# A change to a kernel

A Trainium2 kernel in raw Bass. Each change is traced through the code before it is run; then its result is given, and at the end why.

## The inputs

From the reference program:

~~~python
kernel_name = 'mk_sandwich_d1_jaxref_r8_f4ca7e'
~~~

The reference program's inputs, by name, type and shape:

~~~text
L0_attn_x: float32 [8, 512, 128]
L0_attn_w_q: float32 [16, 64, 128]
L0_attn_w_k: float32 [16, 64, 128]
L0_attn_w_v: float32 [16, 64, 128]
L0_attn_w_o: float32 [1024, 128]
L0_ffn_wqkv: float32 [2, 128, 1536]
L0_ffn_q_scale: float32 [2, 64]
L0_ffn_k_scale: float32 [2, 64]
L0_ffn_wo: float32 [2, 512, 128]
L0_ffn_ln_g: float32 [2, 128]
L0_ffn_ln_b: float32 [2, 128]
L0_ffn_w1: float32 [2, 128, 682]
L0_ffn_b1: float32 [2, 682]
L0_ffn_w2: float32 [2, 341, 128]
L0_ffn_b2: float32 [2, 128]
~~~

## The kernel

This version passes the check below. Parts that the changes do not touch are left out, as marked.

~~~python
from contextlib import ExitStack
import numpy as np
import concourse.bass as bass
from concourse import mybir
F32 = mybir.dt.float32
F32R = mybir.dt.float32r
F16 = mybir.dt.float16
BF16 = mybir.dt.bfloat16
ALU = mybir.AluOpType
ACT = mybir.ActivationFunctionType
AX = mybir.AxisListType
P = 128
BATCH, T, C = 8, 512, 128
NT = T // P
H, DK = 16, 64
PAIRS = H // 2
DEPTH = 2
LH, LD = 8, 64
LPAIRS = LH // 2
INNER = LH * LD
WINDOW = 64
HID = int(C * 4 * 2 / 3)
HC = [(0, 128), (128, 128), (256, HID - 256)]
EPS = 1e-5
MASKED = -1e30
SW = [P * (j + 1) for j in range(NT)]
SO = [sum(SW[:j]) for j in range(NT)]
SCORES = sum(SW)
TG = [[(0, 0), (0, 1), (1, 1), (0, 2)], [(1, 2), (2, 2), (0, 3), (1, 3)], [(2, 3), (3, 3)]]
TG_NEEDS = [max(j for _, j in blks) for blks in TG]
TO = {blk: 512 * g + P * n for g, blks in enumerate(TG) for n, blk in enumerate(blks)}
POOL_STEPS = 5
class Signal:
    def __init__(self, nc, ctx, name, per, credit=0, over=0):
        self.sem, self.per, self.credit, self.over = ctx.enter_context(nc.semaphore(name)), per, credit, over
    def at(self, it, n):
        if isinstance(it, tuple):
            l, b = it
            return l * (BATCH * self.per + self.over) + b * self.per + (n + self.credit)
        return it * self.per + (n + self.credit)
class Steps:
    def __init__(self, eng, raised):
        self.eng, self.raised, self.n, self.it = eng, raised, 0, 0
    def start(self, it):
        self.it, self.n = it, 0
    def did(self, ins):
        ins.then_inc(self.raised.sem, 1)
        self.n += 1
    def settle(self):
        self.eng.wait_ge(self.raised.sem, self.raised.at(self.it, self.n))
    def end(self):
        assert self.n == self.raised.per, (self.n, self.raised.per)
def sandwich(nc, x, w_q, w_k, w_v, w_o, wqkv, q_scale, k_scale, wo, ln_g, ln_b, w1, b1, w2, b2,
             ident_c, causal_c, band_c, rope_cos_c, rope_sin_c, out):
    ctx = ExitStack()
    with ctx:
        def sb(name, shape, dt=F32):
            return ctx.enter_context(nc.sbuf_tensor(name, shape, dt))
        def sem(name):
            return ctx.enter_context(nc.semaphore(name))
        def sig(name, per, credit=0, over=0):
            return Signal(nc, ctx, name, per, credit, over)
        bank = [ctx.enter_context(nc.psum_tensor(f"bank{i}", [P, 512], F32)) for i in range(6)]
        wide = ctx.enter_context(nc.psum_tensor("wide", [P, 1024], F32))
        ypart = bank[3]
        x1 = sb("x1", [P, (BATCH + 1) * NT, C])
        xf = sb("xf", [P, (BATCH + 2) * NT, C])
        ident = sb("ident", [P, P])
# ... lines 69 to 76 left out
        mh = [big[0][:, H * C * n:H * C * (n + 1)].rearrange("p (h c) -> p h c", h=H) for n in range(2)]
        wv = [big[1][:, H * DK * n:H * DK * (n + 1)] for n in range(2)]
        wog = [big[1][:, 1024 * (2 + n):1024 * (3 + n)].rearrange("p (g c) -> p g c", g=PAIRS) for n in range(2)]
# ... lines 80 to 92 left out
        xn = sb("xn", [P, NT, C])
        xt = [sb(f"xt_{s}", [P, T], F32R) for s in ("hi", "lo")]
        mid = [sb(f"mid{n}", [P, 2048], F32R) for n in range(2)]
        zt = [mid[0][:, 1024 * n:1024 * n + 1024].rearrange("p (a t) -> p a t", a=2) for n in range(2)]
        negmax = sb("negmax", [P, 2, NT])
        rsum = sb("rsum", [P, 2, 2, NT])
        rinv = sb("rinv", [P, 2, NT])
        yt = [mid[1][:, T * n:T * n + T] for n in range(2)]
        work = sb("work", [P, 4 * SCORES])
        prob = work[:, 0:2 * SCORES].rearrange("p (a n) -> p a n", a=2)
        pt = [work[:, (2 + n) * SCORES:(3 + n) * SCORES].bitcast(F16).rearrange("p (a n) -> p a n", a=2)
              for n in range(2)]
        vv = [sb(f"v_{s}", [P, NT, H * DK], F16) for s in ("hi", "lo")]
        ysb = sb("ysb", [P, 2, NT, 2, DK])
        tail = sb("tail", [P, T])
# ... lines 108 to 131 left out
        pre_pe, pre_act, pre_dve, pre_pool = sem("pre_pe"), sem("pre_act"), sem("pre_dve"), sem("pre_pool")
        lay_pe, lay_act, lay_dve = sem("lay_pe"), sem("lay_act"), sem("lay_dve")
        n_step = sig("n_step", 2 * NT)
        a_step = sig("a_step", 2 * NT * 2 + NT + PAIRS + 1)
        a_left = sig("a_left", NT, NT)
        xh_ready, xt_ps, xt_hi, xt_lo = sig("xh_ready", NT), sig("xt_ps", 1), sig("xt_hi", 1), sig("xt_lo", 1)
        v_ps, v_hi, v_lo = sig("v_ps", 8), sig("v_hi", 8), sig("v_lo", 8)
        z_ps, z_hi, z_lo = sig("z_ps", H), sig("z_hi", H), sig("z_lo", H)
        s_ps, s_max, s_exp = sig("scores_ps", H * NT), sig("scores_max", H * NT), sig("probs_ready", H * NT, H * NT)
        pt_ps, pt_hi, pt_lo = sig("pt_ps", 3 * H), sig("pt_hi", 3 * H), sig("pt_lo", 3 * H, 3 * H)
        y_ps, y_norm = sig("y_ps", PAIRS), sig("y_norm", PAIRS, PAIRS)
        yt_ps, yt_hi, yt_lo = sig("yt_ps", PAIRS), sig("yt_hi", PAIRS), sig("yt_lo", PAIRS)
        a_ps, a_sb, a_back = sig("a_ps", 1), sig("a_sb", 1), sig("a_back", 1)
        r_step = sig("r_step", 2 * NT, over=7)
# ... lines 146 to 168 left out
        a_root = sig("a_var", 2), sig("a_rstd", 2)
        c_root = sig("c_var", 1, over=2), sig("c_rstd", 1, over=2)
        d_root = sig("d_var", 1), sig("d_rstd", 1)
        def hold(eng, semaphore, value):
            eng.wait_ge(semaphore, value)
            eng.sem_inc(held, 1)
        def barrier(eng, n):
            eng.drain().then_inc(phase, 1)
            hold(eng, phase, n * 5)
        def variance(dve, steps, src, root):
            for j in range(NT):
                steps.did(dve.bn_stats(stats[:, j, :], src(j)))
            hold(dve, steps.raised.sem, steps.raised.at(steps.it, steps.n))
            for j in range(NT):
                steps.did(dve.bn_aggr(mv[:, j, :], stats[:, j, :]))
            steps.settle()
            dve.tensor_scalar(vare[:, :], mv[:, :, 1], EPS, None, ALU.add).then_inc(root[0].sem, 1)
        def normed(dve, steps, src, root, it, k, dst, last):
            dve.wait_ge(root[1].sem, root[1].at(it, k + 1))
            for j in range(NT):
                ins = dve.tensor_scalar(dst(j), src(j), mv[:, j, 0:1], rstd[:, j:j + 1],
                                        ALU.subtract, ALU.mult)
                if last is None:
                    steps.did(ins)
                else:
                    ins.then_inc(last.sem, 1)
        def layer_norm(dve, steps, src, root, it, k, dst, last):
            variance(dve, steps, src, root)
            normed(dve, steps, src, root, it, k, dst, last)
        def inverse_root(pool, root, it, k):
            pool.wait_ge(root[0].sem, root[0].at(it, k + 1))
            pool.tensor_tensor(rstd[:, :], vare[:, :], mhalf[:, 0:NT], ALU.pow).then_inc(root[1].sem, 1)
        def three(pe, acc, left, right, start=True, stop=True):
            pe.matmul(acc, left[0], right[0], start=start, stop=False)
            pe.matmul(acc, left[0], right[1], start=False, stop=False)
            return pe.matmul(acc, left[1], right[0], start=False, stop=stop)
        def slot_free(n):
            return (0, -1, 1)[n]
        def cut(pair, f):
            return [f(t) for t in pair]
        block = ctx.enter_context(nc.Block())
        raw_q = stage[0:DK, 0:H * C].rearrange("d (h c) -> d h c", h=H)
        raw_k = stage[0:DK, H * C:2 * H * C].rearrange("d (h c) -> d h c", h=H)
        raw_v = sq[:, :].rearrange("p (g c) -> p g c", g=PAIRS)
# ... lines 213 to 219 left out
        def _(sp):
            sp.dma_start(ident[:, :], ident_c).then_inc(s_const, 16)
            sp.dma_start(raw_q, w_q.rearrange("h d c -> d h c")).then_inc(s_weights, 16)
            sp.dma_start(raw_k, w_k.rearrange("h d c -> d h c")).then_inc(s_weights, 16)
# ... lines 224 to 226 left out
            sp.dma_start(raw_band, band_c).then_inc(s_const, 16)
            sp.dma_start(x1[:, 0:BATCH * NT, :], x.rearrange("b (j p) c -> p (b j) c", p=P)).then_inc(s_x, 16)
            sp.dma_start(rope[:, 0, :, :, :], rope_cos_c.rearrange("(j p) a d -> p j a d", p=P)).then_inc(s_const, 16)
            sp.dma_start(rope[:, 1, :, :, :], rope_sin_c.rearrange("(j p) a d -> p j a d", p=P)).then_inc(s_const, 16)
# ... lines 231 to 233 left out
                def layer(w, pattern="o a b -> (o a) b", **kw):
                    return w[bass.ds(l, 1)].rearrange(pattern, **kw)
# ... lines 236 to 326 left out
                def c_copy(it, b, d):
                    hold(pool, chn.sem, chn.at(it, NT * d))
                    pool.tensor_copy(hs[:, :, 0:C // 2], xf[:, bass.ds((b + d) * NT, NT), 0:C // 2]).then_inc(chs.sem, 1)
# ... lines 330 to 349 left out
        def _(act):
            def copy(dst, src):
                return act.activation(dst, src, ACT.Copy)
            act.wait_ge(s_const, 80)
            act.wait_ge(s_weights, 64)
            copy(ident16[:, :], ident[:, :]).then_inc(pre_act, 1)
            copy(causal[:, :], raw_causal).then_inc(pre_act, 1)
            copy(band[:, :, :].rearrange("p a n -> p (a n)"), raw_band).then_inc(pre_act, 1)
            copy(wog[0][:, :, :], raw_o).then_inc(pre_act, 1)
            for n in range(4):
                act.wait_ge(pre_pe, n + 1)
                act.activation(mh[0][:, 4 * n:4 * n + 4, :].rearrange("p h c -> p (h c)"), bank[n][:, :],
                               ACT.Copy, scale=DK ** -0.5).then_inc(pre_act, 1)
            for n in range(2):
                act.wait_ge(pre_pe, n + 5)
                copy(wv[0][:, 512 * n:512 * n + 512], bank[4 + n][:, :]).then_inc(pre_act, 1)
            barrier(act, 1)
            def a_exp(b, h, j):
                n = h * NT + j
                act.wait_ge(s_max.sem, s_max.at(b, n + 1))
                act.activation(prob[:, h % 2, SO[j]:SO[j] + SW[j]], bank[n % 3][:, 0:SW[j]], ACT.Exp,
                               bias=negmax[:, h % 2, j:j + 1],
                               accum_out=rsum[:, h // 2 % 2, h % 2, j:j + 1]).then_inc(s_exp.sem, 1)
            def a_pt(b, h, g):
                n = 3 * h + g
                w = P * len(TG[g])
                act.wait_ge(pt_ps.sem, pt_ps.at(b, n + 1))
                copy(pt[0][:, h % 2, 512 * g:512 * g + w], bank[3 + n % 2][:, 0:w]).then_inc(pt_hi.sem, 1)
            def a_z(b, h):
                act.wait_ge(z_ps.sem, z_ps.at(b, h + 1))
                copy(zt[0][:, h % 2, :], bank[5][:, :]).then_inc(z_hi.sem, 1)
            def a_yt(b, p):
                act.wait_ge(yt_ps.sem, yt_ps.at(b, p + 1))
                copy(yt[0][:, :], bank[5][:, :]).then_inc(yt_hi.sem, 1)
            def a_xt(b):
                act.wait_ge(xt_ps.sem, xt_ps.at(b, 1))
                copy(xt[0][:, :], bank[5][:, :]).then_inc(xt_hi.sem, 1)
            def a_v(b, groups):
                for g in groups:
                    act.wait_ge(v_ps.sem, v_ps.at(b, g + 1))
                    copy(vv[0][:, g // 2, 512 * (g % 2):512 * (g % 2) + 512], bank[g % 3][:, :]).then_inc(v_hi.sem, 1)
            act.sem_inc(s_exp.sem, s_exp.credit)
            a_xt(0)
            a_v(0, range(8))
            a_z(0, 0)
            with act.Fori(0, BATCH) as b:
                for h in range(H):
                    if h:
                        a_pt(b, h - 1, 0)
                        a_pt(b, h - 1, 1)
                    a_exp(b, h, 0)
                    if h + 1 < H:
                        a_z(b, h + 1)
                    a_exp(b, h, 1)
                    if h:
                        a_pt(b, h - 1, 2)
                    a_exp(b, h, 2)
                    a_exp(b, h, 3)
                    if h >= 4 and h % 2 == 0:
                        a_yt(b, (h - 4) // 2)
                a_pt(b, H - 1, 0)
                a_pt(b, H - 1, 1)
                a_xt(b + 1)
                a_pt(b, H - 1, 2)
                a_yt(b, PAIRS - 2)
                a_v(b + 1, range(4))
                a_yt(b, PAIRS - 1)
                a_v(b + 1, range(4, 8))
                act.wait_ge(a_ps.sem, a_ps.at(b, 1))
                copy(tail[:, :], wide[:, 512:1024]).then_inc(a_sb.sem, 1)
                a_z(b + 1, 0)
            barrier(act, 2)
            def b_exp(it, j, p):
                q = j * LPAIRS + p
                act.wait_ge(bmax.sem, bmax.at(it, q + 1))
                m0 = 1 if j % NT == 0 else 0
                w = LD * (3 - m0)
                for e in range(2):
                    act.activation(lprob[:, q % 2, m0:3, e, :],
                                   bank[q % 2][:, e * w:(e + 1) * w].rearrange("p (m n) -> p m n", n=LD), ACT.Exp,
                                   bias=lneg[:, q % 4, e:e + 1],
                                   accum_out=lsum[:, j % 2, 2 * p + e:2 * p + e + 1]).then_inc(bexp.sem, 1)
# ... lines 432 to 458 left out
            def b_ot(it, j):
                act.wait_ge(bot_ps.sem, bot_ps.at(it, j + 1))
                copy(ot[0][:, :, P * j:P * j + P], bank[5][:, :].rearrange("p (c n) -> p c n", c=LPAIRS)).then_inc(bot_hi.sem, 1)
# ... lines 462 to 511 left out
                def c_xt(it, d):
                    act.wait_ge(ct_ps.sem, ct_ps.at(it, d + 1))
                    copy(xt[0][:, :], bank[5][:, :]).then_inc(ct_hi.sem, 1)
# ... lines 515 to 541 left out
        def _(dve):
            dve.wait_ge(s_const, 80)
            dve.wait_ge(s_weights, 64)
            dve.wait_ge(pre_act, 4)
            dve.tensor_tensor(wog[1][:, :, :], raw_o, wog[0][:, :, :].bitcast(F32), ALU.subtract).then_inc(pre_dve, 1)
            for n in range(4):
                dve.wait_ge(pre_act, n + 5)
# ... lines 549 to 556 left out
            barrier(dve, 1)
            def low(dst, full, high):
                return dve.tensor_tensor(dst, full, high.bitcast(F32) if high.dtype == F32R else high, ALU.subtract)
            def a_max(b, h, j):
                n = h * NT + j
                dve.wait_ge(s_ps.sem, s_ps.at(b, n + 1))
                dve.tensor_reduce(negmax[:, h % 2, j:j + 1], bank[n % 3][:, 0:SW[j]], AX.X, ALU.max,
                                  negate=True).then_inc(s_max.sem, 1)
            def a_pt(b, h, g):
                n = 3 * h + g
                w = P * len(TG[g])
                dve.wait_ge(pt_hi.sem, pt_hi.at(b, n + 1))
                low(pt[1][:, h % 2, 512 * g:512 * g + w], bank[3 + n % 2][:, 0:w],
                    pt[0][:, h % 2, 512 * g:512 * g + w]).then_inc(pt_lo.sem, 1)
            def a_z(b, h):
                dve.wait_ge(z_hi.sem, z_hi.at(b, h + 1))
                low(zt[1][:, h % 2, :], bank[5][:, :], zt[0][:, h % 2, :]).then_inc(z_lo.sem, 1)
            def a_norm(b, p, steps):
                dve.wait_ge(y_ps.sem, y_ps.at(b, p + 1))
                steps.did(dve.reciprocal(rinv[:, :, :], rsum[:, p % 2, :, :]))
                steps.settle()
                dve.tensor_tensor(ysb[:, p % 2, :, :, :].rearrange("p j e n -> p e j n"),
                                  wide[:, 0:512].rearrange("p (e j n) -> p e j n", e=2, j=NT),
                                  rinv[:, :, :, None].to_broadcast([P, 2, NT, DK]), ALU.mult).then_inc(y_norm.sem, 1)
            def a_yt(b, p):
                dve.wait_ge(yt_hi.sem, yt_hi.at(b, p + 1))
                low(yt[1][:, :], bank[5][:, :], yt[0][:, :]).then_inc(yt_lo.sem, 1)
            dve.sem_inc(pt_lo.sem, pt_lo.credit)
            dve.sem_inc(y_norm.sem, y_norm.credit)
            def a_xt(b):
                dve.wait_ge(xt_hi.sem, xt_hi.at(b, 1))
                low(xt[1][:, :], bank[5][:, :], xt[0][:, :]).then_inc(xt_lo.sem, 1)
            def a_v(b, groups):
                for g in groups:
                    dve.wait_ge(v_hi.sem, v_hi.at(b, g + 1))
                    v = [t[:, g // 2, 512 * (g % 2):512 * (g % 2) + 512] for t in vv]
                    low(v[1], bank[g % 3][:, :], v[0]).then_inc(v_lo.sem, 1)
            def ahead(b):
                nsteps = Steps(dve, n_step)
                nsteps.start(b)
                layer_norm(dve, nsteps, lambda j: x1[:, bass.ds(b * NT + j, 1), :].rearrange("p o c -> p (o c)"),
                           n_root, b, 0, lambda j: xh[:, j, :], xh_ready)
                nsteps.end()
            dve.sem_inc(a_left.sem, a_left.credit)
            steps = Steps(dve, a_step)
            ahead(0)
            a_xt(0)
            a_v(0, range(8))
            a_z(0, 0)
            with dve.Fori(0, BATCH) as b:
                steps.start(b)
                here = bass.ds(b * NT, NT)
                def tile_of(t):
                    return lambda j: t[:, bass.ds(b * NT + j, 1), :].rearrange("p o c -> p (o c)")
                def at_step(h):
                    if h and h <= H:
                        a_pt(b, h - 1, 0)
                    if h < H:
                        a_max(b, h, 0)
                    if h and h <= H:
                        a_pt(b, h - 1, 1)
                    if h < H:
                        a_max(b, h, 1)
                    if h + 1 < H:
                        a_z(b, h + 1)
                    if h == H:
                        a_xt(b + 1)
                    if h < H:
                        a_max(b, h, 2)
                    if h and h <= H:
                        a_pt(b, h - 1, 2)
                    if h < H:
                        a_max(b, h, 3)
                    if h >= 4 and h % 2 == 0:
                        a_yt(b, (h - 4) // 2)
                    if h >= 3 and h % 2:
                        a_norm(b, (h - 3) // 2, steps)
                    if h == H // 2:
                        ahead(b + 1)
                for h in range(H + 2):
                    at_step(h)
                a_v(b + 1, range(4))
                a_yt(b, PAIRS - 1)
                a_v(b + 1, range(4, 8))
                a_z(b + 1, 0)
                hold(dve, a_back.sem, a_back.at(b, 1))
                back = bank[5][:, :].rearrange("p (j c) -> p j c", j=NT)
                layer_norm(dve, steps, lambda j: back[:, j, :], a_root, b, 0, lambda j: xn[:, j, :], a_left)
                dve.wait_ge(a_left.sem, a_left.at(b, NT))
                steps.did(dve.tensor_tensor(x1[:, here, :], x1[:, here, :], xn[:, :, :], ALU.add))
                hold(dve, steps.raised.sem, steps.raised.at(steps.it, steps.n))
                layer_norm(dve, steps, tile_of(x1), a_root, b, 1, tile_of(xf), None)
                steps.settle()
                steps.end()
            barrier(dve, 2)
            half = LD // 2
            def b_rot(it, j, part):
                src = wide[:, :].rearrange("p (a h d) -> p a h d", a=2, h=LH)
                ra = rot_a[:, :].rearrange("p (a h d) -> p a h d", a=2, h=LH)
                rb = rot_b[:, :].rearrange("p (a h d) -> p a h d", a=2, h=LH)
                def table(f, lo, hi):
                    return ropes[:, f, j % NT, :, None, lo:hi].to_broadcast([P, 2, LH, hi - lo])
                if part == 0:
                    dve.wait_ge(bsq.sem, bsq.at(it, j + 1))
                    dve.wait_ge(p_step.sem, p_step.at(it, POOL_STEPS * j - 2))
                    dve.tensor_tensor(ra, src, table(0, 0, LD), ALU.mult).then_inc(r_step.sem, 1)
                else:
                    dve.tensor_tensor(rb[:, :, :, 0:half], src[:, :, :, half:LD], table(1, 0, half),
                                      ALU.mult).then_inc(r_step.sem, 1)
                    dve.wait_ge(r_step.sem, r_step.at(it, 2 * j + 2))
                    dve.tensor_tensor(rb[:, :, :, half:LD], src[:, :, :, 0:half], table(1, half, LD),
                                      ALU.mult).then_inc(brot.sem, 1)
# ... lines 669 to 795 left out
                def c_normed(it, d):
                    normed(dve, csteps, lambda j: hs[:, j, :], c_root, it, d, lambda j: xh[:, j, :], chn)
# ... lines 798 to 828 left out
            with dve.Fori(0, BATCH) as b:
# ... lines 830 to 834 left out
                dsteps.end()
                dve.tensor_tensor(x1[:, here, :], x1[:, here, :], xh[:, :, :], ALU.add).then_inc(d_out.sem, 1)
                dve.wait_ge(d_out.sem, d_out.at(b, 1))
        @block.tensor
        def _(pe):
# ... lines 840 to 851 left out
            barrier(pe, 1)
            def a_z(b, h, first_free):
                pe.wait_ge(*first_free)
                three(pe, bank[5][:, :], cut(mh, lambda t: t[:, h, :]), cut(xt, lambda t: t[:, :])).then_inc(z_ps.sem, 1)
            def a_scores(b, h, j):
                n = h * NT + j
                if n >= 3:
                    pe.wait_ge(s_exp.sem, s_exp.at(b, n - 2))
                if n == 0:
                    pe.wait_ge(v_lo.sem, v_lo.at(b, 8))
                if j == 0:
                    pe.wait_ge(z_lo.sem, z_lo.at(b, h + 1))
                acc = bank[n % 3]
                z = cut(zt, lambda t: t[:, h % 2, P * j:P * j + P])
                three(pe, acc[:, 0:SW[j]], z, cut(xt, lambda t: t[:, 0:SW[j]]), stop=False)
                pe.matmul(acc[:, SW[j] - P:SW[j]], ident16[:, :], causal[:, :], start=False, stop=True).then_inc(s_ps.sem, 1)
            def a_turn(b, h, g):
                n = 3 * h + g
                pe.wait_ge(s_exp.sem, s_exp.at(b, NT * h + TG_NEEDS[g] + 1))
                pe.wait_ge(pt_lo.sem, pt_lo.at(b, n - 1))
                for k, (i, j) in enumerate(TG[g]):
                    mm = pe.transpose(bank[3 + n % 2][:, P * k:P * k + P],
                                      prob[:, h % 2, SO[j] + P * i:SO[j] + P * i + P], ident[:, :])
                mm.then_inc(pt_ps.sem, 1)
            def a_pv(b, h):
                if h % 2 == 0:
                    pe.wait_ge(y_norm.sem, y_norm.at(b, h // 2))
                pe.wait_ge(pt_lo.sem, pt_lo.at(b, 3 * h + 3))
                for j in range(NT):
                    for i in range(j + 1):
                        at = TO[(i, j)]
                        acc = wide[:, 256 * (h % 2) + DK * j:256 * (h % 2) + DK * j + DK]
                        mm = three(pe, acc, cut(pt, lambda t: t[:, h % 2, at:at + P]),
                                   cut(vv, lambda t: t[:, i, DK * h:DK * h + DK]), start=i == 0, stop=i == j)
                if h % 2:
                    mm.then_inc(y_ps.sem, 1)
            def a_yturn(b, p, first_free):
                pe.wait_ge(*first_free)
                pe.wait_ge(y_norm.sem, y_norm.at(b, p + 1))
                for j in range(NT):
                    mm = pe.transpose(bank[5][:, P * j:P * j + P],
                                      ysb[:, p % 2, j, :, :].rearrange("p e n -> p (e n)"), ident[:, :])
                mm.then_inc(yt_ps.sem, 1)
            def a_out(b, p):
                pe.wait_ge(yt_lo.sem, yt_lo.at(b, p + 1))
                mm = three(pe, wide[:, 512:1024], cut(wog, lambda t: t[:, p, :]), cut(yt, lambda t: t[:, :]),
                           start=p == 0, stop=p == PAIRS - 1)
                if p == PAIRS - 1:
                    mm.then_inc(a_ps.sem, 1)
            def a_xt(b):
                pe.wait_ge(xh_ready.sem, xh_ready.at(b, NT))
                for j in range(NT):
                    mm = pe.transpose(bank[5][:, P * j:P * j + P], xh[:, j, :], ident[:, :])
                mm.then_inc(xt_ps.sem, 1)
            def a_v(b, groups):
                for g in groups:
                    if g == 0:
                        pe.wait_ge(xt_lo.sem, xt_lo.at(b, 1))
                    if g >= 3:
                        pe.wait_ge(v_lo.sem, v_lo.at(b, g - 2))
                    i, n0 = g // 2, 512 * (g % 2)
                    three(pe, bank[g % 3][:, :], cut(xt, lambda t: t[:, P * i:P * i + P]),
                          cut(wv, lambda t: t[:, n0:n0 + 512])).then_inc(v_ps.sem, 1)
            a_xt(0)
            a_v(0, range(8))
            a_z(0, 0, (xt_lo.sem, xt_lo.at(0, 1)))
            with pe.Fori(0, BATCH) as b:
                for h in range(H):
                    if h:
                        a_turn(b, h - 1, 0)
                        a_turn(b, h - 1, 1)
                    a_scores(b, h, 0)
                    a_scores(b, h, 1)
                    if h + 1 < H:
                        a_z(b, h + 1, (a_left.sem, a_left.at(b, 0)) if h == 0 else
                            (yt_lo.sem, yt_lo.at(b, (h - 5) // 2 + 1)) if h >= 5 and h % 2 else
                            (z_lo.sem, z_lo.at(b, h + 1)))
                    a_scores(b, h, 2)
                    if h:
                        a_turn(b, h - 1, 2)
                    a_scores(b, h, 3)
                    if h >= 2:
                        a_pv(b, h - 2)
                    if h >= 4 and h % 2 == 0:
                        a_yturn(b, (h - 4) // 2, (z_lo.sem, z_lo.at(b, min(h + 2, H))))
                    if h >= 5 and h % 2:
                        a_out(b, (h - 5) // 2)
                a_turn(b, H - 1, 0)
                a_turn(b, H - 1, 1)
                pe.wait_ge(yt_lo.sem, yt_lo.at(b, PAIRS - 2))
                a_xt(b + 1)
                a_turn(b, H - 1, 2)
                a_pv(b, H - 2)
                a_yturn(b, PAIRS - 2, (xt_lo.sem, xt_lo.at(b + 1, 1)))
                a_pv(b, H - 1)
                a_out(b, PAIRS - 2)
                a_v(b + 1, range(4))
                a_yturn(b, PAIRS - 1, (yt_lo.sem, yt_lo.at(b, PAIRS - 1)))
                a_v(b + 1, range(4, 8))
                a_out(b, PAIRS - 1)
                a_z(b + 1, 0, (yt_lo.sem, yt_lo.at(b, PAIRS)))
                pe.wait_ge(a_sb.sem, a_sb.at(b, 1))
                pe.wait_ge(z_lo.sem, z_lo.at(b + 1, 1))
                for j in range(NT):
                    mm = pe.transpose(bank[5][:, P * j:P * j + P], tail[:, P * j:P * j + P], ident[:, :])
                mm.then_inc(a_back.sem, 1)
            barrier(pe, 2)
            def b_qk(it, j):
                h = cut(xt, lambda t: t[:, P * (j % NT):P * (j % NT) + P])
                if j == 1:
                    pe.wait_ge(brot.sem, brot.at(it, 1))
                elif j >= 2:
                    pe.wait_ge(bqt_lo.sem, bqt_lo.at(it, 3 * (j - 1)))
                for n in range(2):
                    mm = three(pe, wide[:, 512 * n:512 * n + 512], h, cut(wl, lambda t: t[:, 512 * n:512 * n + 512]))
                mm.then_inc(bqk_ps.sem, 1)
            def b_v(it, j):
# ... lines 969 to 973 left out
                elif j > 3:
                    pe.wait_ge(bot_lo.sem, bot_lo.at(it, j - 3))
                three(pe, bank[5][:, :], h, cut(wl, lambda t: t[:, 1024:1536])).then_inc(bv_ps.sem, 1)
            def b_turn(it, j):
                pe.wait_ge(bqk.sem, bqk.at(it, j + 1))
# ... lines 979 to 1142 left out
_INS = ["L0_attn_x", "L0_attn_w_q", "L0_attn_w_k", "L0_attn_w_v", "L0_attn_w_o", "L0_ffn_wqkv", "L0_ffn_q_scale",
        "L0_ffn_k_scale", "L0_ffn_wo", "L0_ffn_ln_g", "L0_ffn_ln_b", "L0_ffn_w1", "L0_ffn_b1", "L0_ffn_w2", "L0_ffn_b2"]
def kernel(**inputs):
# ... lines 1146 to 1150 left out
    for name, a in given.items():
        a = np.ascontiguousarray(a)
        arrays[f"in_{name}"] = a
        args.append(nc.dram_tensor(f"in_{name}", a.shape, mybir.dt.from_np(a.dtype), kind="ExternalInput").ap())
    args.append(nc.dram_tensor("out_0", (BATCH, T, C), F32, kind="ExternalOutput").ap())
# ... lines 1156 to 1159 left out
~~~

## The check

Each version is built for the chip and then run in the instruction-level simulator with its race detector on. The run must end, and the outputs must be finite and agree with the reference within bounds. A version can fail by a data race, a semaphore race, a deadlock, NaN or inf, wrong values, a read of memory that it has not written, or a refusal by the build. The simulator fills memory that was never written with NaN and refuses most reads of bytes that still belong to an earlier tile. The race detector takes semaphore waits and drains, with what follows from them, as order. Queue order serves between TensorE's matmuls and transposes, except in the row-tile case below; on another engine it does not order a compute instruction's write after an earlier compute instruction's read, whatever the distance. It also counts as data races, when nothing orders them, two engines on one PSUM bank and 32-partition quadrant, reads included; two matmuls from different row tiles of one tiling mode into one bank and quadrant; and two Pool instructions in which different Q7 cores both read or both write the same 16 partitions, the cores being counted from each operand's start partition. A wait on an engine's compute instruction covers its earlier compute instructions. Most reads of SBUF or PSUM bytes last written under another tensor's name are refused, padding included.

## Change 1, to the kernel above

~~~diff
--- before.py
+++ after.py
@@ -132,13 +132,14 @@
         pre_pe, pre_act, pre_dve, pre_pool = sem("pre_pe"), sem("pre_act"), sem("pre_dve"), sem("pre_pool")
         lay_pe, lay_act, lay_dve = sem("lay_pe"), sem("lay_act"), sem("lay_dve")
         n_step = sig("n_step", 2 * NT)
-        a_step = sig("a_step", 2 * NT * 2 + NT + PAIRS + 1)
+        a_step = sig("a_step", 2 * NT * 2 + NT + 1)
         a_left = sig("a_left", NT, NT)
         xh_ready, xt_ps, xt_hi, xt_lo = sig("xh_ready", NT), sig("xt_ps", 1), sig("xt_hi", 1), sig("xt_lo", 1)
         v_ps, v_hi, v_lo = sig("v_ps", 8), sig("v_hi", 8), sig("v_lo", 8)
         z_ps, z_hi, z_lo = sig("z_ps", H), sig("z_hi", H), sig("z_lo", H)
         s_ps, s_max, s_exp = sig("scores_ps", H * NT), sig("scores_max", H * NT), sig("probs_ready", H * NT, H * NT)
         pt_ps, pt_hi, pt_lo = sig("pt_ps", 3 * H), sig("pt_hi", 3 * H), sig("pt_lo", 3 * H, 3 * H)
+        rinv_ready = sig("rinv_ready", PAIRS)
         y_ps, y_norm = sig("y_ps", PAIRS), sig("y_norm", PAIRS, PAIRS)
         yt_ps, yt_hi, yt_lo = sig("yt_ps", PAIRS), sig("yt_hi", PAIRS), sig("yt_lo", PAIRS)
         a_ps, a_sb, a_back = sig("a_ps", 1), sig("a_sb", 1), sig("a_back", 1)
@@ -206,6 +207,8 @@
             return (0, -1, 1)[n]
         def cut(pair, f):
             return [f(t) for t in pair]
+        def score_bank(n):
+            return bank[n % (H * NT) % 3]
         block = ctx.enter_context(nc.Block())
         raw_q = stage[0:DK, 0:H * C].rearrange("d (h c) -> d h c", h=H)
         raw_k = stage[0:DK, H * C:2 * H * C].rearrange("d (h c) -> d h c", h=H)
@@ -367,7 +370,7 @@
             def a_exp(b, h, j):
                 n = h * NT + j
                 act.wait_ge(s_max.sem, s_max.at(b, n + 1))
-                act.activation(prob[:, h % 2, SO[j]:SO[j] + SW[j]], bank[n % 3][:, 0:SW[j]], ACT.Exp,
+                act.activation(prob[:, h % 2, SO[j]:SO[j] + SW[j]], score_bank(n)[:, 0:SW[j]], ACT.Exp,
                                bias=negmax[:, h % 2, j:j + 1],
                                accum_out=rsum[:, h // 2 % 2, h % 2, j:j + 1]).then_inc(s_exp.sem, 1)
             def a_pt(b, h, g):
@@ -381,43 +384,73 @@
             def a_yt(b, p):
                 act.wait_ge(yt_ps.sem, yt_ps.at(b, p + 1))
                 copy(yt[0][:, :], bank[5][:, :]).then_inc(yt_hi.sem, 1)
-            def a_xt(b):
-                act.wait_ge(xt_ps.sem, xt_ps.at(b, 1))
+            def a_xt(b, d):
+                act.wait_ge(xt_ps.sem, xt_ps.at(b, d + 1))
                 copy(xt[0][:, :], bank[5][:, :]).then_inc(xt_hi.sem, 1)
-            def a_v(b, groups):
+            def a_v(b, d, groups):
                 for g in groups:
-                    act.wait_ge(v_ps.sem, v_ps.at(b, g + 1))
-                    copy(vv[0][:, g // 2, 512 * (g % 2):512 * (g % 2) + 512], bank[g % 3][:, :]).then_inc(v_hi.sem, 1)
+                    act.wait_ge(v_ps.sem, v_ps.at(b, 8 * d + g + 1))
+                    copy(vv[0][:, g // 2, 512 * (g % 2):512 * (g % 2) + 512], bank[3 + g % 2][:, :]).then_inc(v_hi.sem, 1)
+            def begin(b, d):
+                h = H * d
+                if d:
+                    a_yt(b, PAIRS - 2)
+                    a_pt(b, H - 2, 2)
+                    a_pt(b, H - 1, 0)
+                a_xt(b, d)
+                if d:
+                    a_pt(b, H - 1, 1)
+                    a_pt(b, H - 1, 2)
+                a_z(b, h)
+                a_v(b, d, (0, 1))
+                a_z(b, h + 1)
+                a_v(b, d, (2, 3))
+                a_exp(b, h, 0)
+                a_exp(b, h, 1)
+                a_v(b, d, (4, 5))
+                a_exp(b, h, 2)
+                a_v(b, d, (6, 7))
+                a_exp(b, h, 3)
+                a_z(b, h + 2)
+                a_exp(b, h + 1, 0)
+                a_pt(b, h, 0)
+                a_exp(b, h + 1, 1)
+                a_exp(b, h + 1, 2)
+                a_pt(b, h, 1)
+                a_exp(b, h + 1, 3)
+            def pair(b, p):
+                if p:
+                    a_yt(b, p - 1)
+                a_pt(b, 2 * p, 2)
+                a_pt(b, 2 * p + 1, 0)
+                a_exp(b, 2 * p + 2, 0)
+                a_exp(b, 2 * p + 2, 1)
+                a_z(b, 2 * p + 3)
+                a_pt(b, 2 * p + 1, 1)
+                a_exp(b, 2 * p + 2, 2)
+                a_pt(b, 2 * p + 1, 2)
+                if p != PAIRS - 2:
+                    a_z(b, 2 * p + 4)
+                a_exp(b, 2 * p + 2, 3)
+                if p == PAIRS:
+                    act.wait_ge(a_ps.sem, a_ps.at(b, 1))
+                    copy(tail[:, :], wide[:, 512:1024]).then_inc(a_sb.sem, 1)
+                a_exp(b, 2 * p + 3, 0)
+                a_pt(b, 2 * p + 2, 0)
+                a_exp(b, 2 * p + 3, 1)
+                a_exp(b, 2 * p + 3, 2)
+                a_pt(b, 2 * p + 2, 1)
+                a_exp(b, 2 * p + 3, 3)
             act.sem_inc(s_exp.sem, s_exp.credit)
-            a_xt(0)
-            a_v(0, range(8))
-            a_z(0, 0)
+            begin(0, 0)
+            pair(0, 0)
+            pair(0, 1)
             with act.Fori(0, BATCH) as b:
-                for h in range(H):
-                    if h:
-                        a_pt(b, h - 1, 0)
-                        a_pt(b, h - 1, 1)
-                    a_exp(b, h, 0)
-                    if h + 1 < H:
-                        a_z(b, h + 1)
-                    a_exp(b, h, 1)
-                    if h:
-                        a_pt(b, h - 1, 2)
-                    a_exp(b, h, 2)
-                    a_exp(b, h, 3)
-                    if h >= 4 and h % 2 == 0:
-                        a_yt(b, (h - 4) // 2)
-                a_pt(b, H - 1, 0)
-                a_pt(b, H - 1, 1)
-                a_xt(b + 1)
-                a_pt(b, H - 1, 2)
-                a_yt(b, PAIRS - 2)
-                a_v(b + 1, range(4))
-                a_yt(b, PAIRS - 1)
-                a_v(b + 1, range(4, 8))
-                act.wait_ge(a_ps.sem, a_ps.at(b, 1))
-                copy(tail[:, :], wide[:, 512:1024]).then_inc(a_sb.sem, 1)
-                a_z(b + 1, 0)
+                for p in range(2, PAIRS - 1):
+                    pair(b, p)
+                begin(b, 1)
+                pair(b, PAIRS)
+                pair(b, PAIRS + 1)
             barrier(act, 2)
             def b_exp(it, j, p):
                 q = j * LPAIRS + p
@@ -560,7 +593,7 @@
             def a_max(b, h, j):
                 n = h * NT + j
                 dve.wait_ge(s_ps.sem, s_ps.at(b, n + 1))
-                dve.tensor_reduce(negmax[:, h % 2, j:j + 1], bank[n % 3][:, 0:SW[j]], AX.X, ALU.max,
+                dve.tensor_reduce(negmax[:, h % 2, j:j + 1], score_bank(n)[:, 0:SW[j]], AX.X, ALU.max,
                                   negate=True).then_inc(s_max.sem, 1)
             def a_pt(b, h, g):
                 n = 3 * h + g
@@ -571,83 +604,115 @@
             def a_z(b, h):
                 dve.wait_ge(z_hi.sem, z_hi.at(b, h + 1))
                 low(zt[1][:, h % 2, :], bank[5][:, :], zt[0][:, h % 2, :]).then_inc(z_lo.sem, 1)
-            def a_norm(b, p, steps):
+            def a_norm(b, p):
                 dve.wait_ge(y_ps.sem, y_ps.at(b, p + 1))
-                steps.did(dve.reciprocal(rinv[:, :, :], rsum[:, p % 2, :, :]))
-                steps.settle()
+                dve.reciprocal(rinv[:, :, :], rsum[:, p % 2, :, :]).then_inc(rinv_ready.sem, 1)
+                dve.wait_ge(rinv_ready.sem, rinv_ready.at(b, p + 1))
                 dve.tensor_tensor(ysb[:, p % 2, :, :, :].rearrange("p j e n -> p e j n"),
                                   wide[:, 0:512].rearrange("p (e j n) -> p e j n", e=2, j=NT),
                                   rinv[:, :, :, None].to_broadcast([P, 2, NT, DK]), ALU.mult).then_inc(y_norm.sem, 1)
             def a_yt(b, p):
                 dve.wait_ge(yt_hi.sem, yt_hi.at(b, p + 1))
                 low(yt[1][:, :], bank[5][:, :], yt[0][:, :]).then_inc(yt_lo.sem, 1)
-            dve.sem_inc(pt_lo.sem, pt_lo.credit)
-            dve.sem_inc(y_norm.sem, y_norm.credit)
-            def a_xt(b):
-                dve.wait_ge(xt_hi.sem, xt_hi.at(b, 1))
+            def a_xt(b, d):
+                dve.wait_ge(xt_hi.sem, xt_hi.at(b, d + 1))
                 low(xt[1][:, :], bank[5][:, :], xt[0][:, :]).then_inc(xt_lo.sem, 1)
-            def a_v(b, groups):
+            def a_v(b, d, groups):
                 for g in groups:
-                    dve.wait_ge(v_hi.sem, v_hi.at(b, g + 1))
+                    dve.wait_ge(v_hi.sem, v_hi.at(b, 8 * d + g + 1))
                     v = [t[:, g // 2, 512 * (g % 2):512 * (g % 2) + 512] for t in vv]
-                    low(v[1], bank[g % 3][:, :], v[0]).then_inc(v_lo.sem, 1)
+                    low(v[1], bank[3 + g % 2][:, :], v[0]).then_inc(v_lo.sem, 1)
             def ahead(b):
                 nsteps = Steps(dve, n_step)
                 nsteps.start(b)
                 layer_norm(dve, nsteps, lambda j: x1[:, bass.ds(b * NT + j, 1), :].rearrange("p o c -> p (o c)"),
                            n_root, b, 0, lambda j: xh[:, j, :], xh_ready)
                 nsteps.end()
+            steps = Steps(dve, a_step)
+            def tile_of(t, b):
+                return lambda j: t[:, bass.ds(b * NT + j, 1), :].rearrange("p o c -> p (o c)")
+            def begin(b, d):
+                h = H * d
+                if d:
+                    a_max(b, H - 1, 3)
+                    a_pt(b, H - 2, 0)
+                    a_pt(b, H - 2, 1)
+                    a_yt(b, PAIRS - 2)
+                    a_pt(b, H - 2, 2)
+                    a_pt(b, H - 1, 0)
+                a_xt(b, d)
+                if d:
+                    a_pt(b, H - 1, 1)
+                    a_pt(b, H - 1, 2)
+                    a_norm(b, PAIRS - 1)
+                a_z(b, h)
+                a_v(b, d, (0, 1))
+                a_z(b, h + 1)
+                a_v(b, d, (2, 3))
+                a_max(b, h, 0)
+                a_max(b, h, 1)
+                a_v(b, d, (4, 5))
+                a_max(b, h, 2)
+                a_v(b, d, (6, 7))
+                a_max(b, h, 3)
+                a_z(b, h + 2)
+                a_max(b, h + 1, 0)
+                a_max(b, h + 1, 1)
+                a_max(b, h + 1, 2)
+            def pair(b, p):
+                behind = p == PAIRS + 1
+                back = wide[:, 512:1024].rearrange("p (j c) -> p j c", j=NT)
+                a_max(b, 2 * p + 1, 3)
+                a_pt(b, 2 * p, 0)
+                a_pt(b, 2 * p, 1)
+                if behind:
+                    hold(dve, a_back.sem, a_back.at(b, 1))
+                    steps.start(b)
+                    variance(dve, steps, lambda j: back[:, j, :], a_root)
+                a_max(b, 2 * p + 2, 0)
+                if p:
+                    a_yt(b, p - 1)
+                a_pt(b, 2 * p, 2)
+                a_max(b, 2 * p + 2, 1)
+                a_pt(b, 2 * p + 1, 0)
+                if behind:
+                    here = bass.ds(b * NT, NT)
+                    normed(dve, steps, lambda j: back[:, j, :], a_root, b, 0, lambda j: xn[:, j, :], a_left)
+                    dve.wait_ge(a_left.sem, a_left.at(b, NT))
+                    steps.did(dve.tensor_tensor(x1[:, here, :], x1[:, here, :], xn[:, :, :], ALU.add))
+                a_max(b, 2 * p + 2, 2)
+                a_z(b, 2 * p + 3)
+                a_pt(b, 2 * p + 1, 1)
+                a_pt(b, 2 * p + 1, 2)
+                if behind:
+                    hold(dve, a_step.sem, a_step.at(b, steps.n))
+                    variance(dve, steps, tile_of(x1, b), a_root)
+                a_max(b, 2 * p + 2, 3)
+                a_max(b, 2 * p + 3, 0)
+                a_max(b, 2 * p + 3, 1)
+                if p != PAIRS - 2:
+                    a_z(b, 2 * p + 4)
+                a_norm(b, p)
+                a_max(b, 2 * p + 3, 2)
+                if behind:
+                    normed(dve, steps, tile_of(x1, b), a_root, b, 1, tile_of(xf, b), None)
+                    steps.settle()
+                    steps.end()
+                if p == PAIRS // 2:
+                    ahead(b + 1)
+            dve.sem_inc(pt_lo.sem, pt_lo.credit)
+            dve.sem_inc(y_norm.sem, y_norm.credit)
             dve.sem_inc(a_left.sem, a_left.credit)
-            steps = Steps(dve, a_step)
             ahead(0)
-            a_xt(0)
-            a_v(0, range(8))
-            a_z(0, 0)
+            begin(0, 0)
+            pair(0, 0)
+            pair(0, 1)
             with dve.Fori(0, BATCH) as b:
-                steps.start(b)
-                here = bass.ds(b * NT, NT)
-                def tile_of(t):
-                    return lambda j: t[:, bass.ds(b * NT + j, 1), :].rearrange("p o c -> p (o c)")
-                def at_step(h):
-                    if h and h <= H:
-                        a_pt(b, h - 1, 0)
-                    if h < H:
-                        a_max(b, h, 0)
-                    if h and h <= H:
-                        a_pt(b, h - 1, 1)
-                    if h < H:
-                        a_max(b, h, 1)
-                    if h + 1 < H:
-                        a_z(b, h + 1)
-                    if h == H:
-                        a_xt(b + 1)
-                    if h < H:
-                        a_max(b, h, 2)
-                    if h and h <= H:
-                        a_pt(b, h - 1, 2)
-                    if h < H:
-                        a_max(b, h, 3)
-                    if h >= 4 and h % 2 == 0:
-                        a_yt(b, (h - 4) // 2)
-                    if h >= 3 and h % 2:
-                        a_norm(b, (h - 3) // 2, steps)
-                    if h == H // 2:
-                        ahead(b + 1)
-                for h in range(H + 2):
-                    at_step(h)
-                a_v(b + 1, range(4))
-                a_yt(b, PAIRS - 1)
-                a_v(b + 1, range(4, 8))
-                a_z(b + 1, 0)
-                hold(dve, a_back.sem, a_back.at(b, 1))
-                back = bank[5][:, :].rearrange("p (j c) -> p j c", j=NT)
-                layer_norm(dve, steps, lambda j: back[:, j, :], a_root, b, 0, lambda j: xn[:, j, :], a_left)
-                dve.wait_ge(a_left.sem, a_left.at(b, NT))
-                steps.did(dve.tensor_tensor(x1[:, here, :], x1[:, here, :], xn[:, :, :], ALU.add))
-                hold(dve, steps.raised.sem, steps.raised.at(steps.it, steps.n))
-                layer_norm(dve, steps, tile_of(x1), a_root, b, 1, tile_of(xf), None)
-                steps.settle()
-                steps.end()
+                for p in range(2, PAIRS - 1):
+                    pair(b, p)
+                begin(b, 1)
+                pair(b, PAIRS)
+                pair(b, PAIRS + 1)
             barrier(dve, 2)
             half = LD // 2
             def b_rot(it, j, part):
@@ -852,23 +917,23 @@
             barrier(pe, 1)
             def a_z(b, h, first_free):
                 pe.wait_ge(*first_free)
-                three(pe, bank[5][:, :], cut(mh, lambda t: t[:, h, :]), cut(xt, lambda t: t[:, :])).then_inc(z_ps.sem, 1)
+                three(pe, bank[5][:, :], cut(mh, lambda t: t[:, h % H, :]), cut(xt, lambda t: t[:, :])).then_inc(z_ps.sem, 1)
             def a_scores(b, h, j):
                 n = h * NT + j
-                if n >= 3:
-                    pe.wait_ge(s_exp.sem, s_exp.at(b, n - 2))
-                if n == 0:
-                    pe.wait_ge(v_lo.sem, v_lo.at(b, 8))
+                pe.wait_ge(s_exp.sem, s_exp.at(b, n - 2 if n % (H * NT) else n))
                 if j == 0:
                     pe.wait_ge(z_lo.sem, z_lo.at(b, h + 1))
-                acc = bank[n % 3]
+                acc = score_bank(n)
                 z = cut(zt, lambda t: t[:, h % 2, P * j:P * j + P])
                 three(pe, acc[:, 0:SW[j]], z, cut(xt, lambda t: t[:, 0:SW[j]]), stop=False)
                 pe.matmul(acc[:, SW[j] - P:SW[j]], ident16[:, :], causal[:, :], start=False, stop=True).then_inc(s_ps.sem, 1)
             def a_turn(b, h, g):
                 n = 3 * h + g
                 pe.wait_ge(s_exp.sem, s_exp.at(b, NT * h + TG_NEEDS[g] + 1))
-                pe.wait_ge(pt_lo.sem, pt_lo.at(b, n - 1))
+                if n % (3 * H) < 2:
+                    pe.wait_ge(v_lo.sem, v_lo.at(b, 8 * (h // H) + 7 + g))
+                else:
+                    pe.wait_ge(pt_lo.sem, pt_lo.at(b, n - 1))
                 for k, (i, j) in enumerate(TG[g]):
                     mm = pe.transpose(bank[3 + n % 2][:, P * k:P * k + P],
                                       prob[:, h % 2, SO[j] + P * i:SO[j] + P * i + P], ident[:, :])
@@ -877,12 +942,13 @@
                 if h % 2 == 0:
                     pe.wait_ge(y_norm.sem, y_norm.at(b, h // 2))
                 pe.wait_ge(pt_lo.sem, pt_lo.at(b, 3 * h + 3))
+                c0 = DK * (h % H)
                 for j in range(NT):
                     for i in range(j + 1):
                         at = TO[(i, j)]
                         acc = wide[:, 256 * (h % 2) + DK * j:256 * (h % 2) + DK * j + DK]
                         mm = three(pe, acc, cut(pt, lambda t: t[:, h % 2, at:at + P]),
-                                   cut(vv, lambda t: t[:, i, DK * h:DK * h + DK]), start=i == 0, stop=i == j)
+                                   cut(vv, lambda t: t[:, i, c0:c0 + DK]), start=i == 0, stop=i == j)
                 if h % 2:
                     mm.then_inc(y_ps.sem, 1)
             def a_yturn(b, p, first_free):
@@ -893,68 +959,98 @@
                                       ysb[:, p % 2, j, :, :].rearrange("p e n -> p (e n)"), ident[:, :])
                 mm.then_inc(yt_ps.sem, 1)
             def a_out(b, p):
+                if p == PAIRS:
+                    pe.wait_ge(a_left.sem, a_left.at(b, NT))
                 pe.wait_ge(yt_lo.sem, yt_lo.at(b, p + 1))
-                mm = three(pe, wide[:, 512:1024], cut(wog, lambda t: t[:, p, :]), cut(yt, lambda t: t[:, :]),
-                           start=p == 0, stop=p == PAIRS - 1)
-                if p == PAIRS - 1:
+                mm = three(pe, wide[:, 512:1024], cut(wog, lambda t: t[:, p % PAIRS, :]), cut(yt, lambda t: t[:, :]),
+                           start=p % PAIRS == 0, stop=p % PAIRS == PAIRS - 1)
+                if p % PAIRS == PAIRS - 1:
                     mm.then_inc(a_ps.sem, 1)
-            def a_xt(b):
-                pe.wait_ge(xh_ready.sem, xh_ready.at(b, NT))
+            def a_xt(b, d):
+                pe.wait_ge(xh_ready.sem, xh_ready.at(b, NT * (d + 1)))
                 for j in range(NT):
                     mm = pe.transpose(bank[5][:, P * j:P * j + P], xh[:, j, :], ident[:, :])
                 mm.then_inc(xt_ps.sem, 1)
-            def a_v(b, groups):
+            def a_v(b, d, groups):
                 for g in groups:
-                    if g == 0:
-                        pe.wait_ge(xt_lo.sem, xt_lo.at(b, 1))
-                    if g >= 3:
-                        pe.wait_ge(v_lo.sem, v_lo.at(b, g - 2))
+                    if g >= 2:
+                        pe.wait_ge(v_lo.sem, v_lo.at(b, 8 * d + g - 1))
+                    elif d:
+                        pe.wait_ge(pt_lo.sem, pt_lo.at(b, 3 * H - 1 + g))
                     i, n0 = g // 2, 512 * (g % 2)
-                    three(pe, bank[g % 3][:, :], cut(xt, lambda t: t[:, P * i:P * i + P]),
+                    three(pe, bank[3 + g % 2][:, :], cut(xt, lambda t: t[:, P * i:P * i + P]),
                           cut(wv, lambda t: t[:, n0:n0 + 512])).then_inc(v_ps.sem, 1)
-            a_xt(0)
-            a_v(0, range(8))
-            a_z(0, 0, (xt_lo.sem, xt_lo.at(0, 1)))
+            def begin(b, d):
+                h = H * d
+                if d:
+                    a_turn(b, H - 2, 2)
+                    a_turn(b, H - 1, 0)
+                    pe.wait_ge(yt_lo.sem, yt_lo.at(b, PAIRS - 1))
+                a_xt(b, d)
+                if d:
+                    a_turn(b, H - 1, 1)
+                    a_turn(b, H - 1, 2)
+                    a_pv(b, H - 2)
+                    a_out(b, PAIRS - 2)
+                    a_pv(b, H - 1)
+                a_z(b, h, (xt_lo.sem, xt_lo.at(b, d + 1)))
+                a_v(b, d, (0, 1))
+                a_z(b, h + 1, (z_lo.sem, z_lo.at(b, h + 1)))
+                a_v(b, d, (2, 3))
+                a_scores(b, h, 0)
+                a_scores(b, h, 1)
+                a_v(b, d, (4, 5))
+                a_scores(b, h, 2)
+                a_scores(b, h, 3)
+                a_v(b, d, (6, 7))
+                a_z(b, h + 2, (z_lo.sem, z_lo.at(b, h + 2)))
+                a_scores(b, h + 1, 0)
+                a_scores(b, h + 1, 1)
+                if d:
+                    a_yturn(b, PAIRS - 1, (z_lo.sem, z_lo.at(b, h + 3)))
+                a_turn(b, h, 0)
+                a_scores(b, h + 1, 2)
+                a_scores(b, h + 1, 3)
+                a_turn(b, h, 1)
+            def pair(b, p):
+                a_scores(b, 2 * p + 2, 0)
+                a_scores(b, 2 * p + 2, 1)
+                a_turn(b, 2 * p, 2)
+                a_turn(b, 2 * p + 1, 0)
+                a_scores(b, 2 * p + 2, 2)
+                a_z(b, 2 * p + 3, (yt_lo.sem, yt_lo.at(b, p)) if p else (z_lo.sem, z_lo.at(b, 3)))
+                a_turn(b, 2 * p + 1, 1)
+                if p == PAIRS:
+                    a_out(b, PAIRS - 1)
+                a_scores(b, 2 * p + 2, 3)
+                a_turn(b, 2 * p + 1, 2)
+                a_pv(b, 2 * p)
+                a_scores(b, 2 * p + 3, 0)
+                if p != PAIRS - 2:
+                    a_z(b, 2 * p + 4, (z_lo.sem, z_lo.at(b, 2 * p + 4)))
+                a_scores(b, 2 * p + 3, 1)
+                a_pv(b, 2 * p + 1)
+                a_turn(b, 2 * p + 2, 0)
+                if p == PAIRS:
+                    pe.wait_ge(a_sb.sem, a_sb.at(b, 1))
+                    for j in range(NT):
+                        mm = pe.transpose(wide[:, 512 + P * j:512 + P * j + P], tail[:, P * j:P * j + P], ident[:, :])
+                    mm.then_inc(a_back.sem, 1)
+                a_scores(b, 2 * p + 3, 2)
+                a_scores(b, 2 * p + 3, 3)
+                a_turn(b, 2 * p + 2, 1)
+                if p and p != PAIRS:
+                    a_out(b, p - 1)
+                a_yturn(b, p, (z_lo.sem, z_lo.at(b, 2 * p + (4 if p == PAIRS - 2 else 5))))
+            begin(0, 0)
+            pair(0, 0)
+            pair(0, 1)
             with pe.Fori(0, BATCH) as b:
-                for h in range(H):
-                    if h:
-                        a_turn(b, h - 1, 0)
-                        a_turn(b, h - 1, 1)
-                    a_scores(b, h, 0)
-                    a_scores(b, h, 1)
-                    if h + 1 < H:
-                        a_z(b, h + 1, (a_left.sem, a_left.at(b, 0)) if h == 0 else
-                            (yt_lo.sem, yt_lo.at(b, (h - 5) // 2 + 1)) if h >= 5 and h % 2 else
-                            (z_lo.sem, z_lo.at(b, h + 1)))
-                    a_scores(b, h, 2)
-                    if h:
-                        a_turn(b, h - 1, 2)
-                    a_scores(b, h, 3)
-                    if h >= 2:
-                        a_pv(b, h - 2)
-                    if h >= 4 and h % 2 == 0:
-                        a_yturn(b, (h - 4) // 2, (z_lo.sem, z_lo.at(b, min(h + 2, H))))
-                    if h >= 5 and h % 2:
-                        a_out(b, (h - 5) // 2)
-                a_turn(b, H - 1, 0)
-                a_turn(b, H - 1, 1)
-                pe.wait_ge(yt_lo.sem, yt_lo.at(b, PAIRS - 2))
-                a_xt(b + 1)
-                a_turn(b, H - 1, 2)
-                a_pv(b, H - 2)
-                a_yturn(b, PAIRS - 2, (xt_lo.sem, xt_lo.at(b + 1, 1)))
-                a_pv(b, H - 1)
-                a_out(b, PAIRS - 2)
-                a_v(b + 1, range(4))
-                a_yturn(b, PAIRS - 1, (yt_lo.sem, yt_lo.at(b, PAIRS - 1)))
-                a_v(b + 1, range(4, 8))
-                a_out(b, PAIRS - 1)
-                a_z(b + 1, 0, (yt_lo.sem, yt_lo.at(b, PAIRS)))
-                pe.wait_ge(a_sb.sem, a_sb.at(b, 1))
-                pe.wait_ge(z_lo.sem, z_lo.at(b + 1, 1))
-                for j in range(NT):
-                    mm = pe.transpose(bank[5][:, P * j:P * j + P], tail[:, P * j:P * j + P], ident[:, :])
-                mm.then_inc(a_back.sem, 1)
+                for p in range(2, PAIRS - 1):
+                    pair(b, p)
+                begin(b, 1)
+                pair(b, PAIRS)
+                pair(b, PAIRS + 1)
             barrier(pe, 2)
             def b_qk(it, j):
                 h = cut(xt, lambda t: t[:, P * (j % NT):P * (j % NT) + P])
~~~

### Trace

Step 1. Diff, in order.
- `a_step` loses PAIRS (29 becomes 21); new signal `rinv_ready`, per 8.
- `score_bank(n)` picks banks 0 to 2 and restarts at each batch.
- ACT: `a_exp` uses `score_bank`; `a_v` moves to banks 3 and 4; the order becomes `begin`, `pair(0,0)`, `pair(0,1)`, then a loop of pairs 2..6, `begin(b,1)`, pairs 8 and 9.
- DVE: same shape; `a_norm` uses `rinv_ready`; layer norm is split inside pair 9 and reads `wide[:, 512:1024]`.
- PE: new waits in scores, turns, v and out; the tail transposes go to `wide[:, 512:1024]`.

Step 2. `a_step`. Each `variance` does 4 + 4, twice is 16, the add is 1, and the second `normed` with `last` None is 4. The total is 21, so `steps.end()` holds. `rinv_ready` gets norms 2..9 per trip, which is 8.

Step 3. Score banks. n = 63 uses bank 0 and n = 64 also bank 0. The wait is `n - 2 if n % (H * NT) else n`, so n = 64 waits for 64 exps, which includes n = 63. n = 65 (bank 1, last user 61) waits for 63 exps and n = 66 (bank 2, last user 62) for 64. n = 67 (bank 0) waits for 65, which includes n = 64. The banks are safe.

Step 4. Banks 3 and 4. v groups 0 and 1 with d = 1 wait for `pt_lo` counts 47 and 48, which are turns n = 46 (bank 3) and 47 (bank 4). Later groups wait for g - 1. Turns n = 48 and 49 wait for `v_lo` 8 + 7 and 8 + 8, groups 6 and 7. That closes both directions.

Step 5. Bank 5. PE order is xt, z0, z1, z2; z3, z4, yturn0; z5, z6, yturn1; and so on. z3 waits for `z_lo` 3, z5 for `yt_lo` 1, yturn1 for `z_lo` 7. Pair 6 skips z16, and yturn6 waits for `z_lo` 16. xt then waits for `yt_lo` 7, yturn7 for `z_lo` 19, z19 for `yt_lo` 8. The next trip's z7 waits for `yt_lo.at(b+1, 2)`, equal to `at(b, 10)`, which is yturn9. Every write follows the DVE reader, and DVE follows ACT.

Step 6. `wide`, second half. `a_out(b,7)` raises `a_ps`, ACT copies and raises `a_sb`, and PE waits for it before the transposes. DVE holds on `a_back`. `a_out(b,8)` waits for `a_left.at(b, NT)`, raised by the last reads of `back`. First half: `a_pv` on even h waits for `y_norm.at(b, h//2)`.

Step 7. SBUF reuse. Does `rinv` get rewritten under its reader? The `y_ps` wait follows a `pv` that waited for the previous `y_norm`, so no. `prob[h%2]` is rewritten after `a_pt(h-2, 2)`, which waited for the last turn. `zt` is rewritten after `z_ps`, behind the scores on PE. `pt` is rewritten behind `turn(h,g)`, issued after `pv(h-2)`; the PSUM page of the Trainium skill says matmuls complete in program order. `rsum` of pair p+1 is rewritten after `s_max` increments that follow `a_norm(p-1)`. `ysb[p%2]` is rewritten after `pv(2p+1)`, behind `yturn(p-2)`. `yt` is rewritten after `yturn(p)`, behind `a_out(p-1)`.

Step 8. Layer norm scratch. `ahead(b+1)` reads `mv` and `rstd`; before pair 9 DVE waits for `xt_hi` in `begin`, which follows PE's wait on `xh_ready`. In pair 9, `a_left.at(b, NT)` precedes the second `variance`, and `hold(dve, a_step.sem, a_step.at(b, steps.n))` covers the add, count 9. The Pool calls are in left-out lines; DVE's order of roots (n, a, a) is unchanged.

Step 9. Start-up progress. DVE `begin` does max(0,0..3) and max(1,0..2). ACT `begin` ends with `a_exp(b, h + 1, 3)`, n = 7, which waits for an eighth `s_max`. That increment comes from the first line of DVE's `pair(0,0)`, `a_max(b, 2 * p + 1, 3)`, i.e. max(1,3). PE's scores(1,3) has n = 7 and waits only for exp n = 4. So ACT gets through once DVE enters the next section.

Step 10. Middle seam. ACT pair 6 ends with exp(15,3); DVE supplies max(15,3) as the first line under `if d:` in `begin`. ACT `begin(b,1)` ends with exp(17,3); DVE pair 8 opens with max(17,3). Pair 9 opens with max(19,3). ACT pair 9 ends with exp(21,3), and its max comes from pair 2 of the next trip, `a_max(b+1, 5, 3)`: (b+1)·64 + 23 equals b·64 + 87 as a zero-based index. DVE is always one max behind, and a following section makes it up.

Step 11. What makes it up after the last trip, b = 7? Count `s_max` increments on DVE: `begin(0,0)` 4 + 3 = 7, each pair 1 + 4 + 3 = 8, `begin(b,1)` 1 + 7 = 8.
- Before the loop: 7 + 8 + 8 = 23.
- Per trip: 5·8 + 8 + 2·8 = 64, so 512 over 8 trips.
- Total: 535.

ACT's exps: `begin` 8, pairs 8 each, so 24 + 512 = 536. Its last wait is `s_max.at(7, 21*4 + 3 + 1)` = 7·64 + 88 = 536. `s_max` has no credit and no other increment in the printed lines.

Step 12. Can DVE still issue one? After the loop comes `barrier(dve, 2)`: a drain, one increment of `phase`, then `hold(eng, phase, n * 5)`, a wait for 10. ACT's share of that comes from `barrier(act, 2)`, placed after `pair(b, PAIRS + 1)`. ACT is stopped in that pair at exp(21,3). So `phase` stays at 9 at most, DVE stays in the barrier, and ACT waits for 536 with the value at 535. PE has issued scores(21,3) (n = 87, needing exps through n = 84) and joins the barrier too. Nothing frees ACT.

Step 13. Remaining end effects. yturn9 of the last trip is never read by ACT or DVE, which leaves an increment unused but blocks nothing. Pair 9's last turn(20,1) is copied by ACT before exp(21,3), while DVE never lowers it; PE does not wait for that.

Step 14. Weighing. The bank, buffer and scratch orders traced all close, so no race is expected before the end of this phase. The unmatched exp on the last trip holds on every schedule: a wait for 536 against 535 increments. The forecast is a deadlock at the second barrier.

Verdict before the run: it deadlocks (chance of passing: 3 in 100).

### Result

The version deadlocked.

~~~text
DeadlockException: Deadlock detected!
simulate(): machine quiescent with 7 timeline(s) still parked — deadlock:
  The program has branches, so an instruction said to be still to come may never run.
  Core 0: ACT is stuck at I-1358 (Activation, kernel.py:373): scores_max (Sem128) is 535 and must be >= 536. Everything found on this core that adds to it has run; DVE I-2844 (TensorReduce, kernel.py:596) is the last in program order.
  Core 0: SP is stuck at I-67 (EventSemaphore): phase (Sem100) is 9 and must be >= 10. PL I-330 (Drain, just after kernel.py:301) would add 1, but comes 14 instructions after I-314, where PL is stuck; 15 more instructions would add to it.
  Core 0: PL is stuck at I-314 (EventSemaphore): phase (Sem100) is 9 and must be >= 10. SP I-154 (Drain, just before kernel.py:257) would add 1, but comes 39 instructions after I-67, where SP is stuck; 15 more instructions would add to it.
  Core 0: DVE is stuck at I-2867 (EventSemaphore): phase (Sem100) is 9 and must be >= 10. PL I-330 (Drain, just after kernel.py:301) would add 1, but comes 14 instructions after I-314, where PL is stuck; 15 more instructions would add to it.
  Core 0: PE is stuck at I-5756 (EventSemaphore): phase (Sem100) is 9 and must be >= 10. PL I-330 (Drain, just after kernel.py:301) would add 1, but comes 14 instructions after I-314, where PL is stuck; 15 more instructions would add to it.
~~~

## Why change 1 failed

Another version passed the same check. Against the failing version:

~~~diff
--- before.py
+++ after.py
@@ -713,6 +713,7 @@
                 begin(b, 1)
                 pair(b, PAIRS)
                 pair(b, PAIRS + 1)
+            a_max(BATCH - 1, 2 * PAIRS + 5, 3)
             barrier(dve, 2)
             half = LD // 2
             def b_rot(it, j, part):
@@ -1051,6 +1052,7 @@
                 begin(b, 1)
                 pair(b, PAIRS)
                 pair(b, PAIRS + 1)
+            pe.matmul(wide[:, 512:1024], wog[0][:, 0, :], yt[0][:, :], start=False, stop=True)
             barrier(pe, 2)
             def b_qk(it, j):
                 h = cut(xt, lambda t: t[:, P * (j % NT):P * (j % NT) + P])
~~~

The last exponential on ACT has no matching maximum on DVE. ACT's `pair` ends with `a_exp(b, 2 * p + 3, 3)`. DVE's stops at `a_max(b, 2 * p + 3, 2)` and leaves column 3 to the next section's first line, `a_max(b, 2 * p + 1, 3)` or `a_max(b, H - 1, 3)`. After the final `pair(b, PAIRS + 1)` no section follows.

DVE raises `scores_max` 7 + 8 + 8 = 23 times before the loop and 64 times in each of 8 trips, 535 in all. ACT's last wait is `s_max.at(7, 88)` = 448 + 88 = 536. ACT I-1358 therefore stops at 535, never reaches `barrier(act, 2)`, and `phase` stays at 9 of 10 for the other four engines.

The deciding rule is in the code and the message: a `wait_ge` needs its count, and everything found that adds to it has run. The added `a_max(BATCH - 1, 2 * PAIRS + 5, 3)` is h = 21, n = 87, the missing increment, and cures the fault. The added `pe.matmul(..., stop=True)` does not feed `scores_max`. It likely closes the group that `a_out(b, PAIRS)` leaves open; what happens without it is not run.

The earlier kernel kept all four maxima and exponentials of a head in one trip. A chip would hang too: the Trainium skill's page on debugging hangs lists unsatisfiable semaphore waits as a cause.

The trace in hindsight. The forecast was right, and by the real cause. Steps 10 to 12 decided it: DVE runs one maximum behind, 535 increments stand against a wait for 536, and `phase` ends at 9. The message shows the same three numbers. Step 8 left the Pool calls open in left-out lines; the run got past them to the second barrier. Step 13 listed end effects without the accumulation group opened by the last `a_out(b, PAIRS)` and not stopped there, which the passing version closes; this run does not show whether it matters. The closures on banks and buffers in steps 3 to 7 agree with the lines; the passing version keeps those lines.

To carry over. When a loop is software-pipelined across trips and one engine's section leaves a piece for the next section, total each signal's increments against the largest wait after the last trip. Check that code after the loop supplies what the missing next section would have.
